# A change to a kernel

A Trainium2 kernel in raw Bass. Each change is traced through the code before it is run; then its result is given, and at the end why.

## The inputs

From the reference program:

~~~python
kernel_name = 'mk_xattn_ffn_d2_seqx_r8_8e0513'
~~~

The reference program's inputs, by name, type and shape:

~~~text
x: float32 [32, 64, 256]
ctx_1024: float32 [32, 64, 128]
L0_xattn_Wq: float32 [256, 256]
L0_xattn_bq: float32 [256]
L0_xattn_Wk: float32 [128, 256]
L0_xattn_bk: float32 [256]
L0_xattn_Wv: float32 [128, 256]
L0_xattn_bv: float32 [256]
L0_xattn_Wkv_dca: float32 [128, 512]
L0_xattn_bkv_dca: float32 [512]
L0_xattn_qn_w: float32 [16]
L0_xattn_qn_b: float32 [16]
L0_xattn_kn_w: float32 [16]
L0_xattn_kn_b: float32 [16]
L0_xattn_kn_dca_w: float32 [16]
L0_xattn_kn_dca_b: float32 [16]
L0_xattn_Wo: float32 [256, 256]
L0_xattn_bo: float32 [256]
L0_ffn_gate_w: float32 [8, 256]
L0_ffn_w1: float32 [8, 352, 256]
L0_ffn_w2: float32 [8, 256, 176]
L1_xattn_Wq: float32 [256, 2048]
L1_xattn_Wk: float32 [128, 2048]
L1_xattn_Wv: float32 [128, 2048]
L1_xattn_Wo: float32 [2048, 256]
L1_xattn_gq: float32 [128]
L1_xattn_gk: float32 [128]
L1_ffn_W_fc: float32 [1024, 256]
L1_ffn_W_proj: float32 [256, 1024]
~~~

## The kernel

This version passes the check below. Parts that the changes do not touch are left out, as marked.

~~~python
from contextlib import ExitStack
import concourse.bass as bass
from concourse import mybir
from concourse.alu_op_type import AluOpType as ALU
ACT = mybir.ActivationFunctionType
F32 = mybir.dt.float32
FR = mybir.dt.float32r
U32 = mybir.dt.uint32
X = mybir.AxisListType.X
P = 128
TOKENS = 2048
DIM = 256
DK = DIM // P
CDIM = 128
SEQ = 64
TILES = TOKENS // P
# ... lines 17 to 19 left out
def pipeline(eng, total, per, stages, lead):
    def step(j, r):
        for lag, stage in stages:
            k, m = divmod(r - lag, per)
            n = (j + k) * per + m
            if not isinstance(j, int) or 0 <= n < total:
                stage(Unit(n, m, j + k))
    bodies = total // per
    for j in range(lead):
        for r in range(per):
            step(j, r)
    if bodies > lead:
        with eng.Fori(lead, bodies) as j:
            for r in range(per):
                step(j, r)
    tail = max(lag for lag, _ in stages)
    for s in range(total, total + tail):
        step(s // per, s % per)
def wait(eng, sem, count):
    if not isinstance(count, int) or count > 0:
        eng.wait_ge(sem, count)
# ... lines 41 to 51 left out
def f32(ap):
    return ap.bitcast(F32)
# ... lines 54 to 62 left out
class Weights:
# ... lines 64 to 66 left out
    def load(self, eng, sem, first=0, end=None):
        for dst, src in self.loads[first:end]:
            eng.dma_start(dst, src).then_inc(sem, 16)
# ... lines 70 to 72 left out
    def low(self, eng, first, width):
        cols = bass.ds(first, width)
        return eng.tensor_tensor(self.tensor[:, 1, cols], self.raw[:, cols], f32(self.tensor[:, 0, cols]),
                                 ALU.subtract)
def attention_narrow(nc, x_in, x_out, ctxt_v, wq_v, wkv_v, wo_v, bq_v, bkv_v, bo_v, norm_v, mask_v, ident,
                     minus_half, following, tables, table_copies):
    HEADS, HD = 16, 16
    QDIM = HEADS * HD
    MAIN = 48
    HC = P // HD
    NC = HEADS // HC
    PAIRS = HEADS // 2
    EPS = 1e-6
    SCALE = float(HD) ** -0.5
    KINDS = ((0, MAIN), (MAIN, SEQ))
    BIAS_ROWS = ((0, 32), (64, 96))
    PER = 4
    LEAD = 2
    with ExitStack() as stack:
# ... lines 92 to 94 left out
        def sem(name):
            return layer_semaphore(nc, stack, held, "n_" + name)
        def bank(name, shape):
            return stack.enter_context(nc.psum_tensor("n_" + name, shape, F32))
        passed = sem("passed")
# ... lines 100 to 105 left out
        bias_f = sb("bias_f", [P, 3 * QDIM])
        bias = sb("bias", [P, 3 * QDIM], FR)
        kinds = sb("kinds", [P, P], FR)
        wsum = sb("wsum", [P, 4, 2 * HEADS])
# ... lines 110 to 113 left out
        xt = sb("xt", [P, PER, DIM])
        xres = sb("xres", [P, PER, DIM])
        ct = sb("ct", [P, PER, P])
# ... lines 117 to 123 left out
        squares = sb("squares", [P, 2 * HEADS, HD])
# ... lines 125 to 131 left out
        qkn = sb("qkn", [P, 2 * HEADS, HD])
# ... lines 133 to 140 left out
        pn = sb("pn", [P, HEADS, SEQ])
        pt = sb("pt", [P, PAIRS, P])
        vb = sb("vb", [P, PER, PAIRS, 2, 2, HD])
        cx = sb("cx", [P, DIM])
        cxt = sb("cxt", [P, 2, DK, P], FR)
        xbo = sb("xbo", [P, DIM])
        qk_ps = bank("qk_ps", [P, 2 * QDIM])
        v_ps = bank("v_ps", [P, 512])
        t_ps = bank("t_ps", [P, 512])
        qkt_ps = bank("qkt_ps", [P, 2, NC, P])
        s_ps = [bank(f"s_ps{c}", [P, HC, SEQ]) for c in range(NC)]
        pt_ps = bank("pt_ps", [P, PAIRS // NC, P])
        cx_ps = bank("cx_ps", [P, PAIRS, 2, 2 * HD])
# ... lines 154 to 159 stand in the diff
        centre_made, bias_zero, bias_in, bias_hi, bias_lo = (sem(n) for n in (
            "centre_made", "bias_zero", "bias_in", "bias_hi", "bias_lo"))
        N_CONST = 1 + P // HD + 1
        centres = [wkv_f[:].rearrange("p (a n) -> p a n", a=2)[:, 0, 0:QDIM],
                   wkv_f[:].rearrange("p (a n) -> p a n", a=2)[:, 1, 0:QDIM], wq_f[:], bias_f[:, 0:2 * QDIM]]
        with nc.Block() as block:
            @block.sync
# ... lines 167 to 172 stand in the diff
                        sp.dma_start(bias_f[row:row + 1, 0:QDIM], bq_v).then_inc(bias_in, 16)
                        sp.dma_start(bias_f[row:row + 1, QDIM:], bkv_v[kind:kind + 1, :]).then_inc(bias_in, 16)
                sp.dma_start(bo[:], bo_v.to_broadcast([P, DIM])).then_inc(const_in, 16)
                for h in range(P // HD):
                    sp.dma_start(norms[h * HD:(h + 1) * HD, :], norm_v).then_inc(const_in, 16)
                sp.dma_start(mask[:], mask_v).then_inc(const_in, 16)
            @block.gpsimd
            def _(pool):
                pool.memset(bias_f[:], 0.0).then_inc(bias_zero, 1)
                make_identity(pool, ident[:], made)
                pool.memset(minus_half[:], -0.5).then_inc(made, 1)
                pool.memset(eps[:], EPS).then_inc(made, 1)
                pool.memset(f32(kinds[:]), 0.0).then_inc(made, 1)
                pool.wait_ge(made, 5)
                for kind, rows in enumerate(BIAS_ROWS):
                    for row in rows:
                        pool.memset(kind_cols(f32(kinds[row:row + 1, :]), kind), 1.0).then_inc(made, 1)
                pool.wait_ge(made, 9)
# ... lines 191 to 196 stand in the diff
                    if i < 2:
                        act.wait_ge(centre_made, (2, 3)[i])
                    else:
                        act.wait_ge(w_in[i], 16)
                    hi = dst[:, 0].rearrange("p a b -> p (a b)")
                    act.copy(hi, src[:]).then_inc(hi_made, 1)
                act.wait_ge(centre_made, 4)
                act.copy(bias[:], bias_f[:]).then_inc(bias_hi, 1)
            @block.vector
            def _(dve):
                for i, (w, groups) in enumerate(zip(centres, (HEADS, HEADS, 2 * HEADS, 2 * HEADS))):
# ... lines 208 to 230 stand in the diff
         psum_made, rsum_made, pn_made, pt_made, pt_out, vb_made, cx_made, cx_out, cxt_made, cxt_hi, cxt_lo,
         o_made, xbo_made, res_made) = (sem(n) for n in (
            "stats_made", "meanvar_made", "vareps_made", "rstd_made", "xn_made", "xnt_made", "xnt_hi", "xnt_lo",
            "cts_hi", "cts_lo", "q_made", "k_made", "v_made", "sq_made", "ssq_made", "msq_made", "logs_made", "seed_made",
            "seed_sq_made", "step_made", "rnorm_made", "qkn_made", "qkt_made", "qz_made", "kt_out", "kb_made",
            "s_made", "max_made", "shift_made", "exp_made", "psum_made", "rsum_made", "pn_made", "pt_made",
            "pt_out", "vb_made", "cx_made", "cx_out", "cxt_made", "cxt_hi", "cxt_lo", "o_made", "xbo_made",
            "res_made"))
        next_in, next_hi, next_lo, tables_in, copied = (sem(n) for n in (
            "next_in", "next_hi", "next_lo", "tables_in", "copied"))
        NEXT = following.columns // TILES
        with nc.Block() as block:
# ... lines 243 to 248 stand in the diff
                    sp.dma_start(ct[:, u.m, :], ctxt_v[:, bass.ds(u.n, 1), :].rearrange("p a n -> p (a n)")).then_inc(ct_in[u.m], 16)
                def store(u):
                    sp.wait_ge(res_made, u.n + 1)
                    sp.dma_start(x_out[bass.ds(u.n, 1)].rearrange("a p d -> p (a d)"), xres[:, u.m, :]).then_inc(stored[u.m], 16)
                def load_res(u):
# ... lines 254 to 260 stand in the diff
                pipeline(sp, TILES, PER, [(0, load), (8, store), (4, load_res), (0, load_next)], LEAD)
                for s in range(PER):
                    sp.wait_ge(stored[s], 16 * (TILES // PER))
            @block.tensor
            def _(pe):
                def done_by(n):
                    return min(n, TILES) if isinstance(n, int) else n
                def scores(u):
                    pe.wait_ge(qz_made, u.n + 1)
                    pe.wait_ge(kb_made, (u.n + 1) * 4)
                    for c in range(NC):
                        wait(pe, shift_made, (u.n - 1) * 4 + 2 * c + 2)
                        for b in range(2):
                            mm = pe.matmul(s_ps[c][:].rearrange("p h k -> p (h k)"), qz[:, u.m % 2, c, b, :],
                                           kb[:, u.m % 2, c, b].rearrange("p h k -> p (h k)"), start=(b == 0), stop=(b == 1))
                        mm.then_inc(s_made, 1)
                def project(u):
# ... lines 278 to 283 left out
                    pe.matmul(qk_ps[:, 0:QDIM], kinds[:], bias[:, 0:QDIM], start=False, stop=True).then_inc(q_made, 1)
                    pe.wait_ge(cts_lo, (u.n + 1) * 2)
                    for out, first, ready in ((qk_ps[:, QDIM:], 0, k_made), (v_ps[:, 0:QDIM], QDIM, v_made)):
# ... lines 287 to 293 left out
                        pe.matmul(out, kinds[:], bias[:, QDIM + first:2 * QDIM + first], start=False,
# ... lines 295 to 343 left out
                pipeline(pe, TILES, PER, [(5, scores), (7, turn_cx), (2, project), (6, turn_probs(0)), (7, output),
                                          (6, turn_probs(1)), (3, turn_qk), (6, mix), (1, turn_x)], LEAD)
            @block.scalar
            def _(act):
                def exps(u):
# ... lines 349 to 351 left out
                def square(u):
# ... lines 353 to 355 left out
                def root_seed(u):
                    act.wait_ge(ssq_made, u.n + 1)
                    act.activation(logs[:], ssq[:], ACT.Ln, bias=eps[:], scale=1.0 / HD).then_inc(logs_made, 1)
# ... lines 359 to 361 left out
                def spread_values(u):
                    act.wait_ge(v_made, u.n + 1)
                    wait(act, cx_made, u.n - PER + 1)
                    for b in range(2):
                        for par in range(2):
                            src = v_ps[b * SEQ:(b + 1) * SEQ, 0:QDIM].rearrange("p (a c d) -> p a c d", a=PAIRS, c=2)[:, :, par, :]
                            act.copy(vb[par * SEQ:(par + 1) * SEQ, u.m, :, b, par, :], src).then_inc(vb_made, 1)
                def copy_qk(u):
                    act.wait_ge(qkt_made, u.n + 1)
                    wait(act, s_made, (u.n - 1) * NC)
                    for c in range(NC):
                        dst = qz[:, u.m % 2, c].rearrange("p b n -> p (b n)")
                        dst = bass.AP(tensor=qz[:].tensor, offset=dst.offset, ap=[list(dst.ap[0]), [P + SEQ, 2], [1, SEQ]])
                        a = act.activation(dst, qkt_ps[:, 0, c, :].rearrange("p (b n) -> p b n", n=SEQ), ACT.Identity,
                                           bias=norms[:, 1:2], scale=norms[:, 0:1])
                    a.then_inc(qz_made, 1)
                    wait(act, kb_made, u.n * 4)
                    for kind in range(2):
                        src = qkt_ps[:, 1].rearrange("p c n -> p (c n)")
                        act.activation(kind_cols(kt[:].rearrange("p c n -> p (c n)"), kind), kind_cols(src, kind),
                                       ACT.Identity, bias=norms[:, 3 + 2 * kind:4 + 2 * kind],
                                       scale=norms[:, 2 + 2 * kind:3 + 2 * kind]).then_inc(kt_out, 1)
                def copy_probs(c):
                    def copy(u):
                        wait(act, cx_made, u.n)
                        half = PAIRS // NC
                        act.wait_ge(pt_made, u.n * NC + c + 1)
                        act.copy(pt[:, c * half:(c + 1) * half, :], pt_ps[:]).then_inc(pt_out, 1)
                    return copy
                def copy_mixed(u):
                    act.wait_ge(cx_made, u.n + 1)
                    wait(act, cxt_made, u.n)
                    for b in range(2):
                        half = slice(b * SEQ, (b + 1) * SEQ)
                        act.copy(cx[half, :].rearrange("p (a d) -> p a d", a=PAIRS), cx_ps[half, :, b, :]).then_inc(cx_out, 1)
                def cx_high(u):
                    act.wait_ge(cxt_made, u.n + 1)
                    wait(act, o_made, u.n)
                    act.copy(cxt[:, 0], t_ps[:, 256:512].rearrange("p (k n) -> p k n", k=DK)).then_inc(cxt_hi, 1)
                def x_high(u):
                    act.wait_ge(xnt_made, u.n + 1)
                    wait(act, q_made, u.n)
                    act.copy(xnt[:, 0], t_ps[:, 0:DIM].rearrange("p (k n) -> p k n", k=DK)).then_inc(xnt_hi, 1)
                def split_high(u):
# ... lines 406 to 425 stand in the diff
                            heads = slice(c * HC, (c + 1) * HC)
                            dve.wait_ge(max_made, u.n * 4 + 2 * c + kind + 1)
                            dve.tensor_tensor(shifted[:, heads, first:end], s_ps[c][:, :, first:end],
                                              smax[:, kind, heads, None].to_broadcast([P, HC, end - first]),
                                              ALU.subtract).then_inc(shift_made, 1)
                def sum_squares(u):
                    dve.wait_ge(sq_made, u.n + 1)
                    wait(dve, seed_made, u.n)
                    dve.tensor_reduce(ssq[:], squares[:], X, ALU.add).then_inc(ssq_made, 1)
                    wait(dve, rnorm_made, u.n)
                    dve.wait_ge(ssq_made, u.n + 1)
                    dve.tensor_scalar(msq[:], ssq[:], 1.0 / HD, EPS, ALU.mult, ALU.add).then_inc(msq_made, 1)
                def normalise(u):
                    dve.wait_ge(seed_made, u.n + 1)
                    dve.tensor_tensor(seed_sq[:], seed[:], seed[:], ALU.mult).then_inc(seed_sq_made, 1)
                    dve.wait_ge(seed_sq_made, u.n + 1)
                    dve.wait_ge(msq_made, u.n + 1)
                    dve.scalar_tensor_tensor(out=step_off[:], in0=seed_sq[:], scalar=-0.5, in1=msq[:], op0=ALU.mult,
                                             op1=ALU.mult).then_inc(step_made, 1)
                    wait(dve, qkn_made, u.n)
                    dve.wait_ge(step_made, u.n + 1)
                    dve.scalar_tensor_tensor(out=rnorm[:], in0=step_off[:], scalar=1.5, in1=seed[:], op0=ALU.add,
                                             op1=ALU.mult).then_inc(rnorm_made, 1)
                    wait(dve, qkt_made, u.n)
                    dve.wait_ge(rnorm_made, u.n + 1)
                    dve.tensor_tensor(qkn[:], qk_ps[:].rearrange("p (h d) -> p h d", d=HD),
                                      rnorm[:, :, None].to_broadcast([P, 2 * HEADS, HD]), ALU.mult).then_inc(qkn_made, 1)
                def sum_probs(u):
                    dve.wait_ge(exp_made, u.n + 1)
                    for kind, (first, end) in enumerate(KINDS):
                        dve.tensor_reduce(psums[:, kind, :], probs[:, :, first:end], X, ALU.add).then_inc(psum_made, 1)
# ... lines 457 to 459 left out
                def cx_low(u):
                    dve.wait_ge(cxt_hi, u.n + 1)
                    dve.tensor_tensor(cxt[:, 1], t_ps[:, 256:512].rearrange("p (k n) -> p k n", k=DK),
                                      f32(cxt[:, 0]), ALU.subtract).then_inc(cxt_lo, 1)
                def layer_norm(u):
                    dve.wait_ge(x_in_t[u.m], 16 * (u.j + 1))
                    wait(dve, meanvar_made, u.n)
                    dve.bn_stats(stats[:], xt[:, u.m, :]).then_inc(stats_made, 1)
# ... lines 468 to 471 left out
                def layer_norm_apply(u):
                    dve.wait_ge(rstd_made, u.n + 1)
                    wait(dve, xnt_made, u.n)
                    dve.tensor_scalar(xn[:], xt[:, u.m, :], meanvar[:, u.m % 2, 0:1], rstd[:, u.m % 2, :], ALU.subtract,
                                      ALU.mult).then_inc(xn_made, 1)
                def x_low(u):
                    dve.wait_ge(xnt_hi, u.n + 1)
                    dve.tensor_tensor(xnt[:, 1], t_ps[:, 0:DIM].rearrange("p (k n) -> p k n", k=DK),
                                      f32(xnt[:, 0]), ALU.subtract).then_inc(xnt_lo, 1)
                def add_residual(u):
                    dve.wait_ge(o_made, u.n + 1)
                    dve.wait_ge(xbo_made, u.n + 1)
                    dve.tensor_tensor(xres[:, u.m, :], t_ps[:, 256:256 + DIM], xbo[:], ALU.add).then_inc(res_made, 1)
# ... lines 485 to 491 stand in the diff
                def scale_probs(u):
                    pool.wait_ge(rsum_made, u.n + 1)
                    wait(pool, pt_made, u.n * NC)
                    for kind, (first, end) in enumerate(KINDS):
                        pool.tensor_tensor(pn[:, :, first:end], probs[:, :, first:end],
                                           rsums[:, kind, :, None].to_broadcast([P, HEADS, end - first]),
                                           ALU.mult).then_inc(pn_made, 1)
                def key_blocks(u):
                    pool.wait_ge(kt_out, (u.n + 1) * 2)
                    wait(pool, s_made, (u.n - 1) * NC)
                    for c in range(NC):
                        for b in range(2):
                            pool.tensor_tensor(kb[:, u.m % 2, c, b],
                                               kt[:, c, None, b * SEQ:(b + 1) * SEQ].to_broadcast([P, HC, SEQ]),
                                               mask[:, :, None].to_broadcast([P, HC, SEQ]), ALU.mult).then_inc(kb_made, 1)
                def layer_norm_root(u):
# ... lines 508 to 510 left out
                    pool.tensor_scalar(vareps[:], meanvar[:, u.m % 2, 1:2], 1e-5, None, ALU.add).then_inc(vareps_made, 1)
                    pool.wait_ge(vareps_made, u.n + 1)
                    pool.tensor_tensor(rstd[:, u.m % 2, :], vareps[:], minus_half[:], ALU.pow).then_inc(rstd_made, 1)
                def split_ctx(u):
                    pool.wait_ge(ct_in[u.m], 16 * (u.j + 1))
                    wait(pool, v_made, u.n - 1)
                    for kind in range(2):
                        stand(pool, passed)
                        pool.tensor_copy(kind_cols(cts[:, u.m % 2, kind, 0, :], kind), kind_cols(ct[:, u.m, :], kind)).then_inc(cts_hi, 1)
                    for kind in range(2):
                        pool.wait_ge(cts_hi, u.n * 2 + kind + 1)
                        pool.tensor_tensor(kind_cols(cts[:, u.m % 2, kind, 1, :], kind), kind_cols(ct[:, u.m, :], kind),
                                           kind_cols(f32(cts[:, u.m % 2, kind, 0, :]), kind), ALU.subtract).then_inc(cts_lo, 1)
                def add_bo(u):
                    pool.wait_ge(xres_in[u.m], 16 * (u.j + 1))
                    wait(pool, res_made, u.n)
                    pool.tensor_tensor(xbo[:], xres[:, u.m, :], bo[:], ALU.add).then_inc(xbo_made, 1)
                pipeline(pool, TILES, PER, [(0, layer_norm_root), (1, split_ctx), (7, add_bo), (5, scale_probs),
# ... lines 529 to 535 left out
def experts(nc, x_in, x_out, w, sel, iota, ident, minus_half, following, ternary, ternary_v):
    EXPERTS, INNER = 8, 176
    NH = EXPERTS * INNER // P
    PER = NH + 1
# ... lines 540 to 542 left out
    UNITS = GROUPS * PER
    AHEAD = PER
# ... lines 545 to 549 left out
    with ExitStack() as stack:
# ... lines 551 to 553 left out
        def sem(name):
            return layer_semaphore(nc, stack, held, "e_" + name)
        def bank(name, shape):
            return stack.enter_context(nc.psum_tensor("e_" + name, shape, F32))
        passed = sem("passed")
# ... lines 559 to 566 left out
        PIECE = ternary.shape[1] // TILES
# ... lines 568 to 576 left out
        (ternary_in, rounded_made, sums_made, scale_raw_made, scale_made, bound_made, above_made, below_made,
         sign_made, ternary_made) = (sem(n) for n in (
# ... lines 579 to 604 left out
        x_in_s, xres_in, stored = sem("x_in_s"), sem("xres_in"), sem("stored")
        (stats_made, meanvar_made, vareps_made, rstd_made, xn_made, xnt_made, xnt_hi, xnt_lo, logits_made, logits_out,
         best_made, best_at_made, place_made, margin_made, odds_made, denom_made, share_made, hit_made, weighed_made,
         comb_made, comb_hi, comb_lo, combt_made, combt_out) = (sem(n) for n in (
# ... lines 609 to 612 left out
        (g_made, u_made, tanh_made, silu_made, gated_made, c_made, spread_made, acted_made, acts_hi, acts_lo, o_made,
         out_made, res_made) = (sem(n) for n in (
# ... lines 615 to 619 left out
        factors_in, next_in, next_hi, next_lo, prod_made, prod_hi, prod_lo = (sem(n) for n in (
            "factors_in", "next_in", "next_hi", "next_lo", "prod_made", "prod_hi", "prod_lo"))
        SPLIT = following.split // UNITS
        def piece_of(u):
            return u.j * (PER // 3) + u.m // 3, u.m // 3 % 2, u.m % 3
        def head_of(u):
            if not isinstance(u.j, int) or u.n == NH - PRODUCTS:
# ... lines 627 to 629 left out
        with nc.Block() as block:
            @block.sync
            def _(sp):
                def load_next(u):
                    if u.n == 0:
                        following.load(sp, next_in, following.FACTORS)
                        half = ternary.shape[1] // 2
                        for i, src in enumerate(ternary_v):
                            sp.dma_start(ternary[:, i * half:(i + 1) * half], src).then_inc(ternary_in, 16)
                def load(u):
                    wait(sp, xnt_made, u.n * 2)
                    sp.dma_start(xn[:], x_in[bass.ds(u.n * GT, GT)].rearrange("t p d -> p t d")).then_inc(x_in_s, 16)
                    if u.n == 0:
                        following.load(sp, factors_in, 0, following.FACTORS)
                def store(u):
                    sp.wait_ge(res_made, (u.n + 1) * GT)
                    sp.dma_start(x_out[bass.ds(u.n * GT, GT)].rearrange("t p d -> p t d"), xres[:]).then_inc(stored, 16)
                def load_res(u):
                    wait(sp, stored, u.n * 16)
                    sp.dma_start(xres[:], x_in[bass.ds(u.n * GT, GT)].rearrange("t p d -> p t d")).then_inc(xres_in, 16)
                pipeline(sp, GROUPS, 1, [(0, load), (2, store), (1, load_res), (1, load_next)], GROUPS)
                sp.wait_ge(stored, 16 * GROUPS)
            @block.tensor
            def _(pe):
                def hidden(u):
# ... lines 655 to 659 left out
                    for i, (ps, read, ready) in enumerate(((g_ps, silu_made, g_made), (u_ps, gated_made, u_made))):
# ... lines 661 to 688 left out
                def turn_x(u):
# ... lines 690 to 692 left out
                    pe.wait_ge(prod_lo, NH - PRODUCTS if isinstance(u.j, int) and u.j == 0 else following.heads)
# ... lines 694 to 728 left out
                pipeline(pe, UNITS, PER, [(PRODUCTS, product), (ACTED, spread_gates), (0, turn_x), (OUT, output), (HID, hidden),
                                          (1, gate_logits), (2, turn_gates)], LEAD)
            @block.scalar
            def _(act):
# ... lines 733 to 753 left out
                def x_high(u):
# ... lines 755 to 782 left out
                pipeline(act, UNITS, PER, [(PRODUCTS, product_high), (ACTED, copy_spread), (0, x_high), (ACTED, acts_high), (HID, sigmoid),
                                           (1, gate_odds), (2, copy_gates), (HID, split_high)], LEAD)
            @block.vector
            def _(dve):
                def gate_up(u):
# ... lines 788 to 791 left out
                    dve.scalar_tensor_tensor(out=silu[:], in0=silu[:], scalar=1.0, in1=g_ps[:], op0=ALU.add,
                                             op1=ALU.mult).then_inc(silu_made, 1)
# ... lines 794 to 796 left out
                    dve.tensor_tensor(gated[:, u.m % 3, :], u_ps[:], silu[:], ALU.mult).then_inc(gated_made, 1)
                def acts_low(u):
# ... lines 799 to 802 left out
                    dve.tensor_tensor(acts[:, u.m % 2, 1, :], gated[:, u.m % 3, :], f32(acts[:, u.m % 2, 0, :]),
                                      ALU.subtract).then_inc(acts_lo, 1)
                def layer_norm(u):
# ... lines 806 to 817 left out
                def layer_norm_apply(u):
# ... lines 819 to 823 left out
                    dve.tensor_scalar(xn[:, t, :], xn[:, t, :], meanvar[:, t, 0:1], rstd[:, t, :], ALU.subtract,
                                      ALU.mult).then_inc(xn_made, 1)
                def x_low(u):
                    if u.m != NH:
                        return
                    for i in range(2):
                        dve.wait_ge(xnt_hi, u.j * 2 + i + 1)
                        cols = slice(i * 256, (i + 1) * 256)
                        dve.tensor_tensor(xnt[:, 1, :, cols], xt_ps[i][:].rearrange("p k t n -> p k (t n)"),
                                          f32(xnt[:, 0, :, cols]), ALU.subtract).then_inc(xnt_lo, 1)
                def choose(u):
# ... lines 835 to 850 left out
                    dve.tensor_tensor(margin[:], best[:, :, 1], best[:, :, 0], ALU.subtract).then_inc(margin_made, 1)
# ... lines 852 to 855 left out
                    dve.tensor_tensor(hit[:], iota[:, None, None, :].to_broadcast([P, GT, 2, EXPERTS]),
                                      place[:, :, :, None].to_broadcast([P, GT, 2, EXPERTS]), ALU.is_equal).then_inc(hit_made, 1)
                    dve.wait_ge(odds_made, g + 1)
                    dve.tensor_scalar(denom[:], odds[:], 2.0, 2.0, ALU.mult, ALU.add).then_inc(denom_made, 1)
# ... lines 860 to 862 left out
                    dve.tensor_tensor(share[:, :, 1], share[:, :, 0], odds[:], ALU.mult).then_inc(share_made, 1)
                    dve.wait_ge(share_made, 2 * g + 2)
                    dve.wait_ge(hit_made, g + 1)
                    dve.tensor_tensor(weighed[:], hit[:], share[:, :, :, None].to_broadcast([P, GT, 2, EXPERTS]),
                                      ALU.mult).then_inc(weighed_made, 1)
                    dve.wait_ge(weighed_made, g + 1)
                    dve.tensor_tensor(comb[:], weighed[:, :, 0, :], weighed[:, :, 1, :], ALU.add).then_inc(comb_made, 1)
# ... lines 870 to 873 left out
                    dve.tensor_tensor(comb2[:, :, EXPERTS:], comb[:], f32(comb2[:, :, 0:EXPERTS]),
                                      ALU.subtract).then_inc(comb_lo, 1)
                def add_residual(u):
# ... lines 877 to 879 left out
                    dve.wait_ge(xres_in, 16 * (u.j + 1))
                    for i in range(2):
                        rows = xres[:, 2 * i:2 * i + 2, :]
                        dve.tensor_tensor(rows, o_ps[i][:], rows, ALU.add).then_inc(res_made, 2)
                def split_low(u):
                    dve.wait_ge(next_hi, u.n + 1)
                    following.low(dve, u.n * SPLIT, SPLIT).then_inc(next_lo, 1)
                def product_low(u):
# ... lines 888 to 891 left out
                    dve.tensor_tensor(following.product(1, h), xt_ps[h % 2][:].rearrange("p k t n -> p (k t n)")[:, 0:DIM],
                                      f32(following.product(0, h)), ALU.subtract).then_inc(prod_lo, 1)
                def sum_piece(u):
# ... lines 895 to 899 left out
                    dve.tensor_reduce(sums[:], rounded[:, s], X, ALU.add, apply_absolute_value=True).then_inc(sums_made, 1)
                def compare_piece(u):
# ... lines 902 to 907 left out
                    dve.tensor_tensor(above[:], rounded[:, s], bound[:, 0, :, None].to_broadcast(full),
                                      ALU.is_gt).then_inc(above_made, 1)
                    dve.tensor_tensor(below[:], rounded[:, s], bound[:, 1, :, None].to_broadcast(full),
                                      ALU.is_lt).then_inc(below_made, 1)
                pipeline(dve, UNITS, PER, [(PRODUCTS, product_low), (0, x_low), (ACTED, acts_low), (2, layer_norm_apply), (HID, gate_up),
                                           (1, choose), (0, layer_norm), (OUT, add_residual), (ACTED, split_low),
                                           (HID, sum_piece), (HID + 1, compare_piece)], LEAD)
            @block.gpsimd
            def _(pool):
                def weigh(u):
# ... lines 918 to 922 left out
                    pool.tensor_tensor(gated[:, u.m % 3, :], gated[:, u.m % 3, :], spread[:], ALU.mult).then_inc(acted_made, 1)
                def layer_norm_root(u):
# ... lines 925 to 931 left out
                    pool.tensor_scalar(vareps[:], meanvar[:, t, 1:2], 1e-5, None, ALU.add).then_inc(vareps_made, 1)
# ... lines 933 to 943 left out
                def scale_piece(u):
# ... lines 945 to 950 left out
                    pool.tensor_scalar(scale_raw[:], sums[:], 1.0 / ROWGROUP, None, ALU.mult).then_inc(scale_raw_made, 1)
# ... lines 952 to 957 left out
                    for k, side in enumerate((1.0, -1.0)):
                        pool.tensor_scalar(bound[:, k], scale[:], side * (0.5 + 2.0 ** -9), None,
                                           ALU.mult).then_inc(bound_made, 1)
                def ternary_piece(u):
# ... lines 962 to 967 left out
                    pool.tensor_tensor(above[:], above[:], below[:], ALU.subtract).then_inc(sign_made, 1)
                    pool.wait_ge(sign_made, t + 1)
                    stand(pool, passed)
                    pool.tensor_tensor(ternary[:, bass.ds(t * PIECE, PIECE)].rearrange("p (g n) -> p g n", n=ROWGROUP),
                                       above[:], scale[:, :, None].to_broadcast(full), ALU.mult).then_inc(ternary_made, 1)
                pipeline(pool, UNITS, PER, [(ACTED, weigh), (1, layer_norm_root), (HID + 2, ternary_piece),
# ... lines 974 to 996 left out
def attention_wide(nc, x_in, x_out, ctx_v, ctxt_v, w, gq_v, gk_v, ident, minus_half, spare):
    HEADS, HD = 16, 128
    QUAD = 4
    QW = QUAD * HD
    NQ = HEADS // QUAD
    PER = 2 * NQ
    UNITS = TILES * NQ
    PAIRS = QUAD // 2
    EPS = 1e-5
    SCALE = float(HD) ** -0.5
    with ExitStack() as stack:
# ... lines 1008 to 1010 left out
        def sem(name):
            return layer_semaphore(nc, stack, held, "w_" + name)
        def bank(name, shape):
            return stack.enter_context(nc.psum_tensor("w_" + name, shape, F32))
        passed = sem("passed")
        wq, wk = (w.tensor[:, :, i * HEADS * HD:(i + n) * HEADS * HD] for i, n in ((0, DK), (DK, 1)))
        wq = wq.rearrange("p a (k n) -> p a k n", k=DK)
        gains = sb("gains", [P, 3])
        xt = sb("xt", [P, 2, DIM])
        xres = sb("xres", [P, 2, DIM])
        ct = sb("ct", [P, 2, P])
# ... lines 1022 to 1029 left out
        squares = sb("squares", [P, 2, QUAD, HD + 1])
# ... lines 1031 to 1052 left out
        gains_in, gain_made, made = sem("gains_in"), sem("gain_made"), sem("made")
        x_in_t = [sem(f"x_in_t{i}") for i in range(2)]
        ct_in = [sem(f"ct_in{i}") for i in range(2)]
        cpad_in = [sem(f"cpad_in{i}") for i in range(2)]
        xres_in = [sem(f"xres_in{i}") for i in range(2)]
        stored = [sem(f"stored{i}") for i in range(2)]
        stats_made, meanvar_made, vareps_made, rstd_made = (sem(n) for n in (
            "stats_made", "meanvar_made", "vareps_made", "rstd_made"))
        xn_made, xnt_made, xnt_hi, xnt_lo = (sem(n) for n in ("xn_made", "xnt_made", "xnt_hi", "xnt_lo"))
        cts_hi, cts_lo = sem("cts_hi"), sem("cts_lo")
        q_made, k_made, sq_made, ssq_made, rnorm_made = (sem(n) for n in (
            "q_made", "k_made", "sq_made", "ssq_made", "rnorm_made"))
        qk_normed, t_made, qt_out, kt_out = (sem(n) for n in ("qk_normed", "t_made", "qt_out", "kt_out"))
        s_made, max_made, shift_made, exp_made, sum_made, rsum_made, pn_made = (sem(n) for n in (
            "s_made", "max_made", "shift_made", "exp_made", "sum_made", "rsum_made", "pn_made"))
        pt_made, pt_out, y_made, y_hi, y_lo, o_made, res_made = (sem(n) for n in (
# ... lines 1069 to 1074 left out
        with nc.Block() as block:
            @block.sync
            def _(sp):
# ... lines 1078 to 1080 left out
                def load(u):
                    t, s = u.n, u.m
                    wait(sp, xn_made, t - 1)
                    sp.dma_start(xt[:, s, :], x_in[bass.ds(t, 1)].rearrange("a p d -> p (a d)")).then_inc(x_in_t[s], 16)
                    wait(sp, cts_lo, t - 1)
                    sp.dma_start(ct[:, s, :], ctxt_v[:, bass.ds(t, 1), :].rearrange("p a n -> p (a n)")).then_inc(ct_in[s], 16)
# ... lines 1087 to 1090 left out
                def store(u):
                    t, s = u.n, u.m
                    sp.wait_ge(res_made, t + 1)
                    sp.dma_start(x_out[bass.ds(t, 1)].rearrange("a p d -> p (a d)"), xres[:, s, :]).then_inc(stored[s], 16)
                def load_res(u):
                    t, s = u.n, u.m
                    wait(sp, stored[s], u.j * 16)
                    sp.dma_start(xres[:, s, :], x_in[bass.ds(t, 1)].rearrange("a p d -> p (a d)")).then_inc(xres_in[s], 16)
                pipeline(sp, TILES, 2, [(0, load), (3, store), (1, load_res)], 3)
                for s in range(2):
                    sp.wait_ge(stored[s], 16 * (TILES // 2))
            @block.tensor
            def _(pe):
# ... lines 1104 to 1127 left out
                def turn_probs(u):
# ... lines 1129 to 1131 left out
                    wait(pe, xnt_lo, min(t + 2, TILES) if isinstance(t, int) else t + 2)
# ... lines 1133 to 1136 left out
                def turn_qk(u):
                    for i, (normed, ps, out) in enumerate(((qn, qt_ps, qt_out), (kn, kt_ps, kt_out))):
                        pe.wait_ge(qk_normed, count(u, i))
                        wait(pe, out, u.n)
                        for h in range(QUAD):
                            mm = pe.transpose(ps[:, h, :], normed[:, u.m % 2, h * HD:(h + 1) * HD], ident[:])
# ... lines 1143 to 1174 left out
                pipeline(pe, UNITS, PER, [(3, project), (2, turn_x), (4, turn_qk), (5, scores), (6, turn_probs),
                                          (7, output), (6, mix)], 1)
            @block.scalar
            def _(act):
                def exps(u):
# ... lines 1180 to 1182 left out
                def square(u):
                    for i, (ready, ps) in enumerate(((q_made, q_ps), (k_made, k_ps))):
                        act.wait_ge(ready, u.n + 1)
                        wait(act, ssq_made, count(u, i) - 2)
                        act.activation(squares[:, i, :, 0:HD], ps[:].rearrange("p (h d) -> p h d", h=QUAD), ACT.Square,
                                       scale=float(HD) ** -0.5).then_inc(sq_made, 1)
                def copy_probs(u):
                    act.wait_ge(pt_made, u.n + 1)
                    wait(act, y_made, u.n)
                    act.copy(pt[:].rearrange("p a n -> p (a n)"), t_ps[:, 0:PAIRS * P]).then_inc(pt_out, 1)
                def copy_qk(u):
# ... lines 1194 to 1202 left out
                def x_high(u):
# ... lines 1204 to 1211 left out
                pipeline(act, UNITS, PER, [(3, square), (2, x_high), (4, copy_qk), (6, copy_probs), (6, y_high),
                                           (5, exps)], 1)
            @block.vector
            def _(dve):
                halves = [slice(b * SEQ, (b + 1) * SEQ) for b in range(2)]
                def maxima(u):
                    dve.wait_ge(s_made, u.n + 1)
                    wait(dve, shift_made, u.n * 2)
                    for half in halves:
                        dve.tensor_reduce(smax[half, :], s_ps[half, :, half], X, ALU.max).then_inc(max_made, 1)
                def shift(u):
                    wait(dve, exp_made, u.n)
                    for b, half in enumerate(halves):
                        dve.wait_ge(max_made, u.n * 2 + b + 1)
                        dve.tensor_tensor(shifted[half], s_ps[half, :, half],
                                          smax[half, :, None].to_broadcast([SEQ, QUAD, SEQ]),
                                          ALU.subtract).then_inc(shift_made, 1)
                def sum_squares(i):
                    def total(u):
                        dve.wait_ge(sq_made, count(u, i))
                        wait(dve, rnorm_made, count(u, i) - 2)
                        dve.tensor_reduce(ssq[:, i, :], squares[:, i], X, ALU.add).then_inc(ssq_made, 1)
                    return total
                def sum_probs(u):
                    dve.wait_ge(exp_made, u.n + 1)
                    dve.tensor_reduce(psums[:], probs[:], X, ALU.add).then_inc(sum_made, 1)
# ... lines 1238 to 1240 left out
                def normalise(i):
                    out, ps = ((qn, q_ps), (kn, k_ps))[i]
                    def scale(u):
                        dve.wait_ge(rnorm_made, count(u, i))
                        wait(dve, t_made, count(u, i) - 4)
                        dve.tensor_tensor(out[:, u.m % 2, :].rearrange("p (h d) -> p h d", h=QUAD),
                                          ps[:].rearrange("p (h d) -> p h d", h=QUAD),
                                          rnorm[:, i, :, None].to_broadcast([P, QUAD, HD]),
                                          ALU.mult).then_inc(qk_normed, 1)
                    return scale
                def y_low(u):
                    dve.wait_ge(y_hi, u.n + 1)
                    dve.tensor_tensor(y[:, 1], y_ps[:], f32(y[:, 0]), ALU.subtract).then_inc(y_lo, 1)
                def layer_norm(u):
# ... lines 1255 to 1257 left out
                    dve.wait_ge(x_in_t[s], 16 * (u.j + 1))
                    dve.bn_stats(stats[:], xt[:, s, :]).then_inc(stats_made, 1)
# ... lines 1260 to 1263 left out
                def layer_norm_apply(u):
# ... lines 1265 to 1269 left out
                    dve.tensor_scalar(xn[:], xt[:, s, :], meanvar[:, 0:1], rstd[:], ALU.subtract,
                                      ALU.mult).then_inc(xn_made, 1)
                def x_low(u):
# ... lines 1273 to 1276 left out
                    dve.tensor_tensor(xnt[:, 1], t_ps[:, 0:DIM].rearrange("p (k n) -> p k n", k=DK),
                                      f32(xnt[:, 0]), ALU.subtract).then_inc(xnt_lo, 1)
                def add_residual(u):
# ... lines 1280 to 1283 left out
                    dve.wait_ge(xres_in[s], 16 * (u.j + 1))
                    dve.tensor_tensor(xres[:, s, :], o_ps[:, 0:DIM], xres[:, s, :], ALU.add).then_inc(res_made, 1)
                dve.wait_ge(gains_in, 32)
                dve.scalar_tensor_tensor(out=gains[:, 2:3], in0=gains[:, 0:1], scalar=SCALE,
                                         in1=gains[:, 1:2], op0=ALU.mult, op1=ALU.mult).then_inc(gain_made, 1)
                pipeline(dve, UNITS, PER, [(3, sum_squares(QUERY)), (3, sum_squares(KEY)), (2, x_low),
                                           (3, normalise(QUERY)), (5, maxima), (3, normalise(KEY)), (5, shift),
                                           (1, layer_norm_apply), (0, layer_norm), (6, y_low), (5, sum_probs),
                                           (7, add_residual)], 1)
            @block.gpsimd
            def _(pool):
                def scale_probs(u):
                    pool.wait_ge(rsum_made, u.n + 1)
                    wait(pool, pt_made, u.n - 1)
                    pool.tensor_tensor(pn[:, u.m % 2], probs[:], rsums[:, :, None].to_broadcast([P, QUAD, SEQ]),
                                       ALU.mult).then_inc(pn_made, 1)
                def root(u):
                    for i in (QUERY, KEY):
                        wait(pool, qk_normed, count(u, i) - 2)
                        pool.wait_ge(ssq_made, count(u, i))
                        pool.tensor_tensor(rnorm[:, i, :], ssq[:, i, :], minus_half[:].to_broadcast([P, QUAD]),
                                           ALU.pow).then_inc(rnorm_made, 1)
                def layer_norm_root(u):
# ... lines 1307 to 1311 left out
                    pool.tensor_scalar(vareps[:], meanvar[:, 1:2], 1e-5, None, ALU.add).then_inc(vareps_made, 1)
                    pool.wait_ge(vareps_made, t + 1)
                    pool.tensor_tensor(rstd[:], vareps[:], minus_half[:], ALU.pow).then_inc(rstd_made, 1)
                def split_ctx(u):
# ... lines 1316 to 1318 left out
                    pool.wait_ge(ct_in[s], 16 * (u.j + 1))
                    wait(pool, k_made, (t - 1) * NQ)
                    stand(pool, passed)
                    pool.tensor_copy(cts[:, s, 0, :], ct[:, s, :]).then_inc(cts_hi, 1)
                    pool.wait_ge(cts_hi, t + 1)
                    pool.tensor_tensor(cts[:, s, 1, :], ct[:, s, :], f32(cts[:, s, 0, :]),
                                       ALU.subtract).then_inc(cts_lo, 1)
                pool.memset(cpad[:], 0.0).then_inc(made, 1)
                pool.memset(squares[:], EPS).then_inc(made, 1)
                pipeline(pool, UNITS, PER, [(3, root), (1, split_ctx), (0, layer_norm_root), (5, scale_probs)], 1)
def ffn_ternary(nc, x_in, x_out, ternary, w1, w2, ident, minus_half):
    HIDDEN = 1024
    GROUP = 64
    NH = HIDDEN // P
# ... lines 1333 to 1339 left out
    with ExitStack() as stack:
# ... lines 1341 to 1343 left out
        def sem(name):
            return layer_semaphore(nc, stack, held, "f_" + name)
        def bank(name, shape):
            return stack.enter_context(nc.psum_tensor("f_" + name, shape, F32))
        passed = sem("passed")
# ... lines 1349 to 1352 left out
        turned_made = sem("turned_made")
        turned_out = [sem(f"turned_out{i}") for i in range(2)]
        if True:
# ... lines 1356 to 1362 left out
            with nc.Block() as block:
                @block.tensor
                def _(pe):
                    for n, (i, blocks, _) in enumerate(turns):
# ... lines 1367 to 1369 left out
                        for at, (a, b) in enumerate(blocks):
# ... lines 1371 to 1375 left out
                def _(act):
                    for n, (_, _, dst) in enumerate(turns):
                        if n % 2 == 0:
                            act.wait_ge(turned_made, n + 1)
                            act.copy(dst, banks[n % 4][:]).then_inc(turned_out[0], 1)
                @block.vector
                def _(dve):
                    for n, (_, _, dst) in enumerate(turns):
                        if n % 2 == 1:
                            dve.wait_ge(turned_made, n + 1)
                            dve.tensor_copy(dst, banks[n % 4][:]).then_inc(turned_out[1], 1)
        xt = sb("xt", [P, 2, DIM])
# ... lines 1388 to 1401 left out
        x_in_t, xres_in, stored = ([sem(f"{n}{i}") for i in range(2)] for n in ("x_in_t", "xres_in", "stored"))
        (stats_made, meanvar_made, vareps_made, rstd_made, xn_made, xnt_made, xnt_hi, xnt_lo, h_made, relu_made,
         square_made, ssq_made, msq_made, rnorm_made, ht_made, ht_hi, ht_lo, o_made, res_made) = (sem(n) for n in (
# ... lines 1405 to 1407 left out
        with nc.Block() as block:
            @block.sync
            def _(sp):
                def load(u):
                    wait(sp, xn_made, u.n - 1)
                    sp.dma_start(xt[:, u.m, :], x_in[bass.ds(u.n, 1)].rearrange("a p d -> p (a d)")).then_inc(x_in_t[u.m], 16)
                def store(u):
                    sp.wait_ge(res_made, u.n + 1)
                    sp.dma_start(x_out[bass.ds(u.n, 1)].rearrange("a p d -> p (a d)"), xres[:, u.m, :]).then_inc(stored[u.m], 16)
                def load_res(u):
                    wait(sp, stored[u.m], u.j * 16)
                    sp.dma_start(xres[:, u.m, :], x_in[bass.ds(u.n, 1)].rearrange("a p d -> p (a d)")).then_inc(xres_in[u.m], 16)
# ... lines 1420 to 1423 left out
            def _(pe):
# ... lines 1425 to 1458 left out
            def _(act):
# ... lines 1460 to 1474 left out
                def x_high(u):
# ... lines 1476 to 1480 left out
            def _(dve):
# ... lines 1482 to 1487 left out
                def layer_norm(u):
# ... lines 1489 to 1494 left out
                def layer_norm_apply(u):
# ... lines 1496 to 1499 left out
                def x_low(u):
# ... lines 1501 to 1511 left out
            def _(pool):
                def square(u):
# ... lines 1514 to 1616 left out
~~~

## The check

Each version is built for the chip and then run in the instruction-level simulator with its race detector on. The run must end, and the outputs must be finite and agree with the reference within bounds. A version can fail by a data race, a semaphore race, a deadlock, NaN or inf, wrong values, a read of memory that it has not written, or a refusal by the build. The simulator fills memory that was never written with NaN and refuses most reads of bytes that still belong to an earlier tile.

## Change 1, to the kernel above

~~~diff
--- before.py
+++ after.py
@@ -154,6 +154,7 @@
         def kind_cols(ap, kind):
             first, end = KINDS[kind]
             return ap.rearrange("p (b k) -> p b k", k=SEQ)[:, :, first:end]
+        x_in_t, ct_in, xres_in, stored = ([sem(f"{n}{i}") for i in range(PER)] for n in ("x_in_t", "ct_in", "xres_in", "stored"))
         w_in = [sem(f"w_in{i}") for i in range(3)]
         const_in, hi_made, lo_made, made, hsum_made = (sem(n) for n in ("const_in", "hi_made", "lo_made", "made", "hsum_made"))
         parts = [(wkv, wkv_f), (wq, wq_f), (wo, wo_f)]
@@ -167,6 +168,9 @@
             def _(sp):
                 for i, (dst, src) in enumerate(((wkv_f, wkv_v), (wq_f, wq_v), (wo_f, wo_v))):
                     sp.dma_start(dst[:], src).then_inc(w_in[i], 16)
+                for t in range(PER):
+                    sp.dma_start(xt[:, t, :], x_in[t]).then_inc(x_in_t[t], 16)
+                    sp.dma_start(ct[:, t, :], ctxt_v[:, t, :]).then_inc(ct_in[t], 16)
                 sp.wait_ge(bias_zero, 1)
                 for kind, rows in enumerate(BIAS_ROWS):
                     for row in rows:
@@ -191,6 +195,14 @@
                 pool.memset(f32(cts[:]), 0.0).then_inc(made, 1)
                 pool.memset(qz[:], 0.0).then_inc(made, 1)
                 pool.memset(vb[:], 0.0).then_inc(made, 1)
+                dst, src = parts[2]
+                pool.wait_ge(hi_made, 3)
+                hi, lo = (dst[:, k].rearrange("p a b -> p (a b)") for k in range(2))
+                pool.tensor_tensor(lo, src[:], f32(hi), ALU.subtract).then_inc(lo_made, 1)
+                pool.wait_ge(bias_hi, 1)
+                row = BIAS_ROWS[1][1]
+                pool.tensor_tensor(bias[row:row + 1, :], bias_f[row:row + 1, :], f32(bias[row:row + 1, :]),
+                                   ALU.subtract).then_inc(bias_lo, 1)
             @block.scalar
             def _(act):
                 for i, (dst, src) in enumerate(parts):
@@ -208,23 +220,19 @@
                     dve.wait_ge((w_in[0], w_in[0], w_in[1], bias_in)[i], (16, 16, 16, 16 * 8)[i])
                     w = w.rearrange("p (g d) -> p g d", d=HD)
                     dve.tensor_reduce(wsum[:, i, 0:groups], w, X, ALU.add).then_inc(hsum_made, 1)
-                    dve.wait_ge(hsum_made, 2 * i + 1)
-                    dve.tensor_scalar(wsum[:, i, 0:groups], wsum[:, i, 0:groups], 1.0 / HD, None,
-                                      ALU.mult).then_inc(hsum_made, 1)
-                    dve.wait_ge(hsum_made, 2 * i + 2)
-                    dve.tensor_tensor(w, w, wsum[:, i, 0:groups, None].to_broadcast([P, groups, HD]),
-                                      ALU.subtract).then_inc(centre_made, 1)
-                for i, (dst, src) in enumerate(parts):
+                    dve.wait_ge(hsum_made, i + 1)
+                    dve.scalar_tensor_tensor(out=w, in0=wsum[:, i, 0:groups, None].to_broadcast([P, groups, HD]),
+                                             scalar=-1.0 / HD, in1=w, op0=ALU.mult, op1=ALU.add).then_inc(centre_made, 1)
+                for i, (dst, src) in enumerate(parts[0:2]):
                     dve.wait_ge(hi_made, i + 1)
                     hi, lo = (dst[:, k].rearrange("p a b -> p (a b)") for k in range(2))
                     dve.tensor_tensor(lo, src[:], f32(hi), ALU.subtract).then_inc(lo_made, 1)
                 dve.wait_ge(bias_hi, 1)
-                for _, row in BIAS_ROWS:
-                    dve.tensor_tensor(bias[row:row + 1, :], bias_f[row:row + 1, :], f32(bias[row:row + 1, :]),
-                                      ALU.subtract).then_inc(bias_lo, 1)
+                row = BIAS_ROWS[0][1]
+                dve.tensor_tensor(bias[row:row + 1, :], bias_f[row:row + 1, :], f32(bias[row:row + 1, :]),
+                                  ALU.subtract).then_inc(bias_lo, 1)
                 dve.wait_ge(const_in, 16 * N_CONST)
                 dve.wait_ge(made, 12)
-        x_in_t, ct_in, xres_in, stored = ([sem(f"{n}{i}") for i in range(PER)] for n in ("x_in_t", "ct_in", "xres_in", "stored"))
         (stats_made, meanvar_made, vareps_made, rstd_made, xn_made, xnt_made, xnt_hi, xnt_lo, cts_hi, cts_lo,
          q_made, k_made, v_made, sq_made, ssq_made, msq_made, logs_made, seed_made, seed_sq_made, step_made,
          rnorm_made, qkn_made, qkt_made, qz_made, kt_out, kb_made, s_made, max_made, shift_made, exp_made,
@@ -243,6 +251,8 @@
             @block.sync
             def _(sp):
                 def load(u):
+                    if isinstance(u.j, int) and u.j == 0:
+                        return
                     wait(sp, xn_made, u.n - 3)
                     sp.dma_start(xt[:, u.m, :], x_in[bass.ds(u.n, 1)].rearrange("a p d -> p (a d)")).then_inc(x_in_t[u.m], 16)
                     wait(sp, cts_lo, (u.n - 3) * 2)
@@ -254,7 +264,7 @@
                     wait(sp, stored[u.m], u.j * 16)
                     sp.dma_start(xres[:, u.m, :], x_in[bass.ds(u.n, 1)].rearrange("a p d -> p (a d)")).then_inc(xres_in[u.m], 16)
                 def load_next(u):
-                    if isinstance(u.j, int) and u.n == 1:
+                    if isinstance(u.j, int) and u.n == PER:
                         following.load(sp, next_in)
                         for dst, src in tables:
                             sp.dma_start(dst, src).then_inc(tables_in, 16)
@@ -406,20 +416,21 @@
                     act.wait_ge(next_in, 16 * len(following.loads))
                     following.high(act, u.n * NEXT, NEXT).then_inc(next_hi, 1)
                 act.preload_act_table_set("natural_log_exp_and_others")
-                pipeline(act, TILES, PER, [(2, x_high), (7, cx_high), (2, square), (5, exps),
-                                           (2, root_seed), (6, copy_probs(0)), (6, copy_probs(1)), (3, copy_qk),
+                pipeline(act, TILES, PER, [(2, x_high), (7, cx_high), (2, square), (6, copy_probs(0)),
+                                           (5, exps), (2, root_seed), (6, copy_probs(1)), (3, copy_qk),
                                            (2, spread_values), (6, copy_mixed), (6, split_high)], LEAD)
                 act.wait_ge(tables_in, 16 * len(tables))
                 for dst, src in table_copies:
                     act.copy(dst, src).then_inc(copied, 1)
             @block.vector
             def _(dve):
-                def shift(u):
+                def maxima(u):
                     for c in range(NC):
                         dve.wait_ge(s_made, u.n * NC + c + 1)
                         for kind, (first, end) in enumerate(KINDS):
                             dve.tensor_reduce(smax[:, kind, c * HC:(c + 1) * HC], s_ps[c][:, :, first:end], X,
                                               ALU.max).then_inc(max_made, 1)
+                def shift(u):
                     wait(dve, exp_made, u.n)
                     for c in range(NC):
                         for kind, (first, end) in enumerate(KINDS):
@@ -485,7 +496,7 @@
                 def split_low(u):
                     dve.wait_ge(next_hi, u.n + 1)
                     following.low(dve, u.n * NEXT, NEXT).then_inc(next_lo, 1)
-                pipeline(dve, TILES, PER, [(2, x_low), (0, layer_norm), (7, split_low), (5, shift), (7, cx_low), (1, layer_norm_apply),
+                pipeline(dve, TILES, PER, [(2, x_low), (0, layer_norm), (7, split_low), (5, maxima), (7, cx_low), (5, shift), (1, layer_norm_apply),
                                            (2, sum_squares), (5, sum_probs), (7, add_residual), (2, normalise)], LEAD)
             @block.gpsimd
             def _(pool):
~~~

### Trace

1. The hunks in order.
- H1: `x_in_t, ct_in, xres_in, stored` are created before the first block.
- H2: SP in block 1 loads `xt[:, t, :]` and `ct[:, t, :]`, t = 0..3, +16 on `x_in_t[t]`, `ct_in[t]`.
- H3: Pool takes the low part of `parts[2]` (`wo`, `wo_f`, `hi_made`, `lo_made`) and bias row 96 (`bias_hi`, `bias_lo`).
- H4: DVE centring becomes one `scalar_tensor_tensor` (`wsum`, `hsum_made`, `centre_made`); DVE keeps `parts[0:2]` and row 32.
- H5: `load` returns for `u.j == 0`.
- H6: `load_next` fires at `u.n == PER` (`next_in`, `tables_in`).
- H7: ACT's `copy_probs(0)` moves before `exps` and `root_seed` (`pt`, `pt_ps`).
- H8: DVE's `shift` splits into `maxima` and `shift`, with `cx_low` between (`s_ps`, `smax`, `t_ps`).

2. H1, H2, H5: are counts and first writers kept? With `LEAD = 2`, j = 0 and 1 are Python ints, so `load` skips n = 0..3 exactly; the `Fori` runs j = 2, 3. Slot t gets 16 in block 1, then 32 at n = 4+t, 48, 64. `dve.wait_ge(x_in_t[u.m], 16 * (u.j + 1))` asks 16 for n = 0..3, 32 for n = 4, 64 for n = 15. The waits dropped for n = 0..3, `xn_made >= n-3` and `cts_lo >= (n-3)*2`, have counts at most 0, which `wait` never emitted. At n = 4, `xn_made >= 1` and `cts_lo >= 2` hold slot 0 until tile 0 is read. Shapes: `x_in[t]` is [128, 256], `ctxt_v[:, t, :]` is [128, 128]. Each DMA has its own semaphore; the slots are written before their first read.

3. H3, `wo` low: Pool waits `hi_made >= 3`. Only ACT increments it, once per part, so 3 means the `wo` high copy is complete, and that copy followed `act.wait_ge(w_in[i], 16)` for i = 2, which orders `wo_f`. Both inputs are SBUF, legal for GpSimd. The output `dst[:, 1]` has the weights' dtype, whose declaration is left out; Pool's `split_ctx` already writes a `tensor_tensor` into `cts[..., 1, :]` with `f32(...)` of the high half as input, the same form.

4. H3, bias row 96. `BIAS_ROWS[1][1]` = 96; DVE keeps `BIAS_ROWS[0][1]` = 32, so both rows of the old loop are still corrected, once each. Pool waits `bias_hi >= 1`, raised by `act.copy(bias[:], bias_f[:])`, which followed `centre_made >= 4`; the centred `bias_f` and the high `bias` are both complete. Pool already addresses partition 96 in `pool.memset(kind_cols(f32(kinds[row:row + 1, :]), kind), 1.0)`. DVE writes partition 32 and Pool partition 96: disjoint. The shared port only blocks, as the Trainium skill (SBUF — State Buffer) states.

5. Do `lo_made` and `bias_lo` now mix two incrementers under a wait? Totals stay 3 and 2. No printed line waits on either: PE's printed stages and both block-1 tails show none. Most of the PE lines 278 to 343 are left out. Block 1 ends with `dve.wait_ge(made, 12)` and no wait on these counts, so the passing code carries DVE's last subtracts into block 2 by the block end. How the block end covers Pool's two new trailing instructions is not in the printed lines. Pool's neighbours: the preceding memsets write `cts`, `qz`, `vb`, none read by the new instructions, so the cross-core warning for consecutive Pool instructions has no shared bytes to act on. `made` still reaches 12 before Pool blocks on `hi_made`. No cycle: ACT waits only on DVE and DMA.

6. H4: `hsum_made` now gains 1 per i, and `hsum_made >= i + 1` asks 1, 2, 3, 4, each the reduce just issued. The value is `(wsum * -1/16) + w`; division by 16 is exact, so it equals the old `w - mean` bit for bit. `centre_made` still reaches 2, 3, 4 as ACT asks. Operands are [128, groups, 16] views, two free dimensions, both SBUF from partition 0, so the quadrant rule for two SBUF inputs is met; `in0` is a stride-0 broadcast, `out` aliases `in1` exactly. `wsum[:, i]` is a separate slice per i. Each reduce reads a different `w` from the one the previous instruction wrote: key halves of `wkv_f`, then `wq_f`, then `bias_f`.

7. H6: at j = 1, r = 0, lag 0: `n = 4`, int j, so the load is issued once. Its reader `split_high` (lag 6) first runs at step 6 behind `next_in >= 16 * len(following.loads)`. Can SP reach step 4? It needs `load(4)` (`xn_made >= 1`, DVE step 1; `cts_lo >= 2`, Pool step 1) and `load_res(0)` with count 0. Neither depends on `next_in`. `tables_in` is waited after ACT's pipeline. Reachable.

8. H7, deadlock: at step s, `copy_probs(0)(s-6)` waits `cx_made >= s-6` (mix(s-7), PE step s-1) and `pt_made` from `turn_probs(0)(s-6)`. PE's step s before it: `scores(s-5)`, `turn_cx(s-7)`, `project(s-2)`. `scores` needs `qz_made`, `kb_made` from earlier steps and `shift_made` for n-1. `turn_probs(0)(s-6)` draws on `pn` from `scale_probs(s-6)` in step s-1. Nothing there needs `exps(s-5)` or `root_seed(s-2)`; `square(s-2)` ahead of it already needs `project(s-2)`. At s = 6: `pt_made >= 1`; at s = 21: n = 15, `pt_made >= 31`, `cx_made >= 15`. Counts per semaphore are unchanged, and `copy_probs(0)` still precedes `(1)` on `pt_out`.

9. H7, PSUM: `pt_ps` is touched by PE and ACT only, through `pt_made`/`pt_out`. The waits inside `exps` are left out; `exps` still precedes `root_seed`, and both still follow `square`.

10. H8, does `smax` lose a guard? `maxima(n)` overwrites `smax` read by `shift(n-1)`. `maxima` waits `s_made >= 2n+c+1`; `scores(n)` for c waited `shift_made >= (n-1)*4 + 2c+2`. n = 1, c = 0: 2, both subtracts of chunk 0; c = 1: 4. n = 15, c = 1: 60 = 15·4. So the reads complete first. `shift` keeps `max_made >= 4n+2c+kind+1` and `exp_made >= n`. `s_ps` is read only by DVE, and `shift_made` still gates PE.

11. H8, `cx_low(s-7)` now sits before `shift(s-5)`. It waits `cxt_hi`, from `cx_high(s-7)`, second in ACT's step s, behind `x_high(s-2)`, `cxt_made` and `o_made >= s-7` (PE step s-1). `turn_cx(s-7)` follows `scores(s-5)`, which needs only `shift(s-6)`; no cycle through `shift(s-5)`.

12. H8, bank `t_ps`: `x_low` still opens the step, `layer_norm_apply` and `add_residual` still follow `cx_low`. Could `cx_low` run beside ACT's `x_high(s-2)`? `cx_high` follows it in ACT's strict FIFO queue and `cx_low` waits for `cx_high` to complete, the chain being the same wait as before. Could the later `shift` remove an order PE relied on? `shift_made` for n now implies `cx_low` issued earlier, which adds order. What is lost is `shift(s-5)` before `cx_low`, hence before `output(s-7)`, which writes `t_ps`, a bank `shift` never touches.

13. Weighing. No printed line yields a certain fault: counts match, centring is bit-equal, both reorders are acyclic. The riskiest new access is Pool's in-place write of `bias[96]` and its write of `wo[:, 1]`, closed on the input side by `pool.wait_ge(bias_hi, 1)` and `pool.wait_ge(hi_made, 3)`, the consumer side of `wo[:, 1]` lying in left-out lines. Next are a build refusal of the broadcast `in0` and a guard hidden in `exps`. The forecast is a pass.

Verdict before the run: it passes the check (chance of passing: 74 in 100).

### Result

The version failed with a data race.

~~~text
RaceCondition: Serialization hazard (Pool instruction with Q7 core 6 reading SBUF partitions 96-111 then Pool instruction with Q7 core 0 reading SBUF partitions 96-111): the earlier instruction is Pool instruction #19 and engine Pool is only synchronized with Pool instructions through #15 when the current instruction issues; two Q7 cores both reading, or both writing, the same 16 SBUF partitions at the same time can corrupt data and hang the Pool engine (seen on trn2 hardware). Make the Pool engine wait for the earlier instruction's completion before it issues the current one.
Earlier instruction:
I-103 :  PL TensorTensor wait:S[n_hi_made]>=3 out=[dt.float32r@n_wo_set+512:[[1024, 128], [1, 512]]] in=[dt.float32@n_wo_f_set:[[512, 128], [1, 512]], dt.float32@n_wo_set:[[1024, 128], [1, 512]]] op=AluOpType.subtract  update:S[n_lo_made]++1
Current instruction:
I-105 :  PL TensorTensor wait:S[n_bias_hi]>=1 out=[dt.float32r@n_bias_set+73728:[[768, 1], [1, 768]]] in=[dt.float32@n_bias_f_set+73728:[[768, 1], [1, 768]], dt.float32@n_bias_set+73728:[[768, 1], [1, 768]]] op=AluOpType.subtract  update:S[n_bias_lo]++1
~~~

## Trying a fix

The message pairs I-103, Pool #19, with I-105. I-103 subtracts `wo`'s high part over 128 partitions, so core 6 reads 96-111. I-105 corrects bias row 96 alone; cores count from its start partition, so core 0 works there. Pool is synchronized only through #15: `hi_made >= 3` and `bias_hi >= 1` are raised by ACT, and neither follows I-103. H3 placed the two side by side; step 5 looked only for shared bytes. The repair must supply I-103's completion. `lo_made` gets two increments from DVE and one from Pool, so 3 counts all of them, and the FIFO cores have then finished the `cts`, `qz` and `vb` memsets too. The reverse pairing, I-105 before block 2's full-width Pool work, has no printed wait; `bias_lo >= 2` closes it, though the block end likely does already.

~~~diff
--- before.py
+++ after.py
@@ -201,7 +201,9 @@
                 pool.tensor_tensor(lo, src[:], f32(hi), ALU.subtract).then_inc(lo_made, 1)
                 pool.wait_ge(bias_hi, 1)
+                pool.wait_ge(lo_made, 3)
                 row = BIAS_ROWS[1][1]
                 pool.tensor_tensor(bias[row:row + 1, :], bias_f[row:row + 1, :], f32(bias[row:row + 1, :]),
                                    ALU.subtract).then_inc(bias_lo, 1)
+                pool.wait_ge(bias_lo, 2)
             @block.scalar
             def _(act):
~~~

`lo_made >= 3` cannot be met before I-103 completes, so core 6 has left partitions 96-111 when I-105 issues. Both new waits ask the full totals, 3 and 2. DVE's shares depend on ACT and DMA, never on these Pool instructions, so no cycle arises, and `made` reaches 12 earlier. The remaining risk is a second fault that this early stop hid, in the moved stages or behind left-out guards such as those in `exps`; a pass is likelier. Chance of passing: 86 in 100.

The patched version passed the check.

The run confirms that ordering the two Pool subtracts cures the fault; the patched version was not run on a chip. It adds more order than needed: `lo_made >= 3` also holds Pool for DVE's two `parts[0:2]` subtracts, and `bias_lo >= 2` for DVE's row 32. That second wait rests on a guess about the block end, and no run tested it alone. Given up is the overlap of Pool's two subtracts with each other, and of the bias subtract with DVE's two `parts[0:2]` subtracts.

## Why change 1 failed

The rule comes from the check's message: two Q7 cores must not both read, or both write, the same 16 partitions at once, here even in different tensors. The Trainium skill (GPSIMD Engine Reference) agrees that consecutive Pool instructions are no barrier. Before the change, `pool.wait_ge(made, 5)` and `pool.wait_ge(made, 9)` fenced the one-row `kinds` memsets, and the bias subtracts ran on DVE.

The trace in hindsight. Step 5 went wrong: "the preceding memsets write `cts`, `qz`, `vb`, none read by the new instructions, so the cross-core warning for consecutive Pool instructions has no shared bytes to act on." It compared the new instructions with the memsets, never with each other, and assumed that only shared bytes matter. Even against the memsets it was wrong: they cover all partitions, and before the patch nothing made Pool wait for their completion before the row 96 subtract.

Step 4 argued from "Pool already addresses partition 96" without reading the waits around those memsets. `pool.wait_ge(made, 9)` separates the single-row `kinds` memsets from a memset of `cts`, a different tensor. That was the printed sign that Pool waits for its own completion when a one-row instruction meets a full-width one.

Step 13 named the right access, and its two waits on ACT's work do order the input data. Its "No printed line yields a certain fault" was false: the printed lines of H3 put the two Pool subtracts side by side with no wait for the first to complete. The counts in steps 2, 6, 8 and 10 recount correctly. The broadcast `in0` that step 13 feared stands in the patched version, which passed.

To carry over. When work moves onto GpSimd, look for two Pool instructions, in either order, whose start partitions differ so that different cores serve the same 16 partitions, such as one on partition 96 alone and one on all 128. Where both read, or both write, those partitions, check that Pool waits for the earlier one's completion before it issues the later one, even where the tensors differ. A wait on a semaphore that another engine raises does not order the two, unless that engine had waited for the earlier instruction, itself or through a chain of other engines' waits.
